# A change to a kernel

A Trainium2 kernel in raw Bass. Each change is traced through the code before it is run; then its result is given, and at the end why.

## The inputs

The reference program's inputs, by name, type and shape:

~~~text
x: float32 [32, 32, 512]
cond_128: float32 [32, 128]
fside_S_0: float32 [32]
L0_cond_weight: float32 [32, 8, 9]
L0_cond_c_weight: float32 [32, 128]
L0_ffn_w_gate: float32 [8, 170, 64]
L0_ffn_w_up: float32 [8, 170, 64]
L0_ffn_w_down: float32 [8, 64, 170]
L1_cond_W0: float32 [128, 128]
L1_cond_b0: float32 [128]
L1_cond_W1: float32 [128, 128]
L1_cond_b1: float32 [128]
L1_cond_W2: float32 [128, 8]
L1_cond_b2: float32 [8]
L1_cond_weight: float32 [8, 32, 32, 1]
L1_cond_bias_k: float32 [8, 32]
L1_ffn_gate_w: float32 [32, 512]
L1_ffn_expert_w: float32 [32, 512, 512]
L1_ffn_expert_b: float32 [32, 512]
~~~

## The kernel

This version passes the check below. Parts that the changes do not touch are left out, as marked.

~~~python
import concourse.bass as bass
from concourse import mybir
from contextlib import ExitStack
F32 = mybir.dt.float32
F32R = mybir.dt.float32r
BF16 = mybir.dt.bfloat16
I32 = mybir.dt.int32
U32 = mybir.dt.uint32
ALU = mybir.AluOpType
ACT = mybir.ActivationFunctionType
AX = mybir.AxisListType
P = 128
NB, CH, D = 32, 32, 512
TOK = NB * CH
NT = TOK // P
NPT = P // CH
R = D // P
TAPS = 9
QW = P + 2
OCT = 8
IN8, HID8, OUT8 = D // OCT, 170, D // OCT
OB = P // OCT
HC = -(-HID8 // OB)
HALF = TOK // 2
TPH = NT // 2
BW = HC * IN8
KC = 8
E = 32
DC = D // P
U = 8
NW = 2 * U
EARLY, MIDDLE = 3, 12
LAG = 5
XU = 2
G0 = E // U - 1
CHUNKS = TOK // P
XMAX = 16
PADROW = 1 << 20
C_ID, C_IO, C_MK, C_TRI, C_THR, C_ONE = 0, 128, 160, 164, 196, 204
CF_W = C_ONE + P
B_UP, B_ONE = 0, P
CB_W = 2 * P
def build_adaln_ffn(nc, a):
    ctx = ExitStack()
    with ctx:
        def dram(name, shape, dt):
            return nc.dram_tensor(name, shape, dt, kind="Internal").ap()
# ... lines 48 to 56 left out
        def put(name, shape, dt, at):
            return nc.alloc_sbuf_tensor_at(name, shape, dt, offset=at)
        def own(name, shape, dt):
            n = 4 if dt != BF16 else 2
            for s in shape[1:]:
                n *= s
            return put(name, shape, dt, region(n))
# ... lines 64 to 66 left out
            def put(self, name, shape, dt):
                n = 4 if dt != BF16 else 2
                for s in shape[1:]:
                    n *= s
                t = put(name, shape, dt, self.at)
                self.at += -(-n // 32) * 32
                assert self.at <= self.end, name
                return t
        MB = R * HC * P * 4
        YB = R * TOK * 4
        r_w = region(EARLY * DC * D * 4)
# ... lines 78 to 88 left out
        r_t = region(4 * D * 4)
# ... lines 90 to 94 left out
        su = Cursor(r_h, 2 * HC * HALF * 4)
        xp = su.put("xp", [P, NB, QW], F32)
        base = su.put("base", [P, 3, BW], F32)
        wc = su.put("wc", [P, 3, P], F32)
        cb = su.put("cb", [P, NB, CH], F32)
        diag = su.put("diag", [NB, NB, CH], F32)
        sel = su.put("sel", [NB, NT, P], F32)
        perm = su.put("perm", [P, OCT, P], BF16)
        wrep = su.put("wrep", [P, CH, KC], F32)
        prod = su.put("prod", [P, CH, KC], F32)
        w0s = su.put("w0s", [P, P], F32)
        w1s = su.put("w1s", [P, P], F32)
        cond, h1, h2 = (su.put(n, [P, NB], F32) for n in ("cond", "h1", "h2"))
        cwt, aggt = (su.put(n, [P, CH], F32) for n in ("cwt", "aggt"))
        asum = su.put("asum", [P, 3], F32)
        w2s, bkr = (su.put(n, [P, KC], F32) for n in ("w2s", "bkr"))
        tern = put("tern", [P, 3, BW], BF16, r_t)
        low = put("low", [P, BW], F32, r_t + 3 * BW * 2)
        convt = put("convt", [P, 2, R, P], F32, r_yr)
        ex = Cursor(r_w, EARLY * DC * D * 4 + 2 * MB + 2 * YB + 2 * HC * HALF * 4 + HC * D * 4)
        wbuf = [ex.put(f"wbuf{i}", [P, DC, D], F32) for i in range(NW)]
        yg = [ex.put(f"yg{i}", [P, D], F32) for i in range(U)]
        xT = [ex.put(f"xT{i}", [P, DC, P], F32) for i in range(2)]
        res = [ex.put(f"res{i}", [P, D], F32) for i in range(U)]
        cf = own("cf", [P, CF_W], F32)
        cbf = own("cbf", [P, CB_W], BF16)
        eb = own("eb", [E, D], F32)
        bd = own("bd", [P, NT, P], F32)
        gwt = own("gwt", [P, DC, E], F32)
        rec = own("rec", [P, NT, 2, 4], I32)
        rect = own("rect", [P, U, 4], I32)
        amat = own("amat", [P, NT, E], BF16)
        b01 = own("b01", [P, 2], F32)
        rows = own("rows", [1, CH + KC], F32)
        att = own("att", [NB, KC], F32)
        sm = own("sm", [NB, 4], F32)
        attx = own("attx", [P, NT, KC], F32)
# ... lines 132 to 150 left out
        before = own("before", [E, XMAX], F32)
        lst = own("lst", [1, 2 * XMAX + 1 + XMAX], F32)
        todo = own("todo", [1, 2 * XMAX + 1], I32)
        bank = [ctx.enter_context(nc.psum_tensor(f"bank{i}", [P, 512], F32)) for i in range(8)]
        CONV = bank[0:2]
        CBB = bank[2:4]
        PG, PU = bank[2:4], bank[5:7]
        PD = (bank[4], bank[7])
        G, UU, DN = bank[0:2], bank[2:4], bank[5:7]
        BY, BT = bank[4], bank[7]
        XT, RS = bank[0:2], bank[2:4]
        def LG(j):
            return DN[0] if j == TPH - 1 else G[0]
        def PS(j):
            return DN[0] if j in (TPH - 2, TPH - 1) else UU[0]
        def sem(name):
            return ctx.enter_context(nc.semaphore(name))
        consts_in, conds_in, base_in, rest_in = (sem(s) for s in ("consts_in", "conds_in", "base_in", "rest_in"))
        xp_in = [sem(f"xp_in{g}") for g in range(NT)]
        acc_in = sem("acc_in")
        pads_in = sem("pads_in")
        w_in = [sem(f"w_in{b}") for b in range(NW)]
        dve_chain, act_chain = sem("dve_chain"), sem("act_chain")
        ctx_mm, diag_done, cb_mm, cb_done = (sem(s) for s in ("ctx_mm", "diag_done", "cb_mm", "cb_done"))
        h1_mm, h1_done, h2_mm, h2_done = (sem(s) for s in ("h1_mm", "h1_done", "h2_mm", "h2_done"))
        att_mm, att_max, att_exp, att_done = (sem(s) for s in ("att_mm", "att_max", "att_exp", "att_done"))
        attx_mm, attx_done, bd_done = (sem(s) for s in ("attx_mm", "attx_done", "bd_done"))
        asum_done, scale_mm, tern_done = (sem(s) for s in ("asum_done", "scale_mm", "tern_done"))
        pg_mm, pg_done, pu_mm, pu_done, pd_mm, pd_done = (sem(s) for s in ("pg_mm", "pg_done", "pu_mm", "pu_done", "pd_mm", "pd_done"))
        conv_mm, convt_done, y0hi_done, y0lo_done = (sem(s) for s in ("conv_mm", "convt_done", "y0hi_done", "y0lo_done"))
# ... lines 181 to 196 left out
        iota = cf[:, C_IO:C_IO + E]
        bmask = cf[:, C_MK:C_MK + NPT]
        ones = cf[:, C_ONE:C_ONE + P]
        NCONST, NCOND, NREST = 5, 11, 5
        block = ctx.enter_context(nc.Block())
        def down_parts(g):
            return () if g < 2 else (g - 2,) if g < NT - 1 else range(NT - 3, OCT)
        @block.sync
        def _(sp):
            sp.dma_start(cond[:], a["condT"]).then_inc(conds_in, 16)
            sp.dma_start(cwt[:], a["cwT"]).then_inc(conds_in, 16)
            sp.dma_start(rows[:], a["rows"]).then_inc(conds_in, 16)
            sp.dma_start(cf[:], a["cf"]).then_inc(consts_in, 16)
            sp.dma_start(xp[:, 0:NPT], a["xp"][:, 0:NPT]).then_inc(xp_in[0], 16)
            sp.dma_start(base[:], a["base"]).then_inc(base_in, 16)
            for g in range(1, NT):
                sp.dma_start(xp[:, NPT * g:NPT * (g + 1)], a["xp"][:, NPT * g:NPT * (g + 1)]).then_inc(xp_in[g], 16)
            sp.dma_start(acc[:], a["x"].rearrange("(j p) d -> p j d", p=P)).then_inc(acc_in, 16)
            sp.dma_start(slots.rearrange("(c p e) w -> p c (e w)", p=P, e=E),
                         a["pads"].unsqueeze(1).to_broadcast([P, CHUNKS + 1, 4 * E])).then_inc(pads_in, 16)
            def load_w(e, b):
                for h_ in range(2):
                    sp.dma_start(wbuf[b][:, 2 * h_:2 * h_ + 2],
                                 a["w"][bass.ds(e, 1), :, 2 * h_:2 * h_ + 2].rearrange("a p c d -> p (a c) d")).then_inc(w_in[b], 16)
            def load_rec(chunk, e, b):
                sp.dma_start(rect[:, b], slots_v[bass.ds(chunk, 1), :, bass.ds(e, 1), :].rearrange("c p e w -> (c p) (e w)")).then_inc(rec_in[b], 16)
            for t in range(EARLY):
                load_w(t, t)
            def store_y(j):
                sp.wait_ge(y_done, j + 1)
                sp.dma_start(y_tab[P * j:P * (j + 1)], yv[:, j % 2]).then_inc(y_stored[j % 2], 16)
# ... lines 228 to 283 left out
        def _(pool):
            for g in range(NT):
                pool.wait_ge(y0hi_done, g + 1)
                nc.gpsimd.tensor_tensor(y0lo[:, :, P * g:P * (g + 1)], convt[:, g % 2], y0hi[:, :, P * g:P * (g + 1)].bitcast(F32), ALU.subtract).then_inc(y0lo_done, 1)
            pool.wait_ge(pads_in, 16)
            pool.wait_ge(rest_in, NREST * 16)
            for j in range(NT):
                pool.wait_ge(slots_done, j + 1)
                for k in range(2):
                    pool.indirect_dma_start(out=slots, out_offset=bass.IndirectOffsetOnAxis(ap=sid[:, j, k:k + 1], axis=0),
                                            in_=rec[:, j, k], in_offset=None).then_inc(recs_out, 16)
            pool.wait_ge(d_mm, NT)
            for b in range(U):
                nc.gpsimd.memset(yg[b][:], 0.0).then_inc(yg_zero, 1)
            pool.wait_ge(yg_zero, U)
            for i in range(2):
                pool.wait_ge(y_stored[i], NT // 2 * 16)
            last_token, last_row = pool.to_reg(TOK - 1), pool.to_reg(TOK + P - 1)
            def gather(n, b, used=None):
                pool.wait_ge(rec_in[b], n * 16)
                if used is not None:
                    pool.wait_ge(xt_mm, used)
                pool.sem_inc(pool_steps, 1)
                pool.indirect_dma_start(out=yg[b][:], out_offset=None, in_=y_tab,
                                        in_offset=bass.IndirectOffsetOnAxis(ap=rect[:, b, 0:1].bitcast(U32), axis=0),
                                        bounds_check=last_token, oob_is_err=False).then_inc(yg_in[b], 16)
            def scatter(t, b):
                pool.wait_ge(res_done, t + 1)
                if not (isinstance(t, int) and t == 0):
                    pool.wait_ge(res_out, t * 16)
                pool.sem_inc(pool_steps, 1)
                pool.indirect_dma_start(out=a["out"], out_offset=bass.IndirectOffsetOnAxis(ap=rect[:, b, 1:2].bitcast(U32), axis=0),
                                        in_=res[b][:], in_offset=None, compute_op=ALU.add,
                                        bounds_check=last_row).then_inc(res_out, 16)
            for t in range(U):
                gather(1, t)
                if t == LAG:
                    pool.wait_ge(out_base, 16 * (NT + 1))
                if t >= LAG:
                    scatter(t - LAG, t - LAG)
            with pool.Fori(0, G0) as g:
                for u in range(U):
                    gather(g + 2, u, g * U + (u + 1))
                    scatter(g * U + (U + u - LAG), (u - LAG) % U)
            for u in range(XU):
                gather(G0 + 2, u, E + u - U + 1)
                scatter(E + u - LAG, (u - LAG) % U)
            for t in range(E + XU - LAG, E + XU):
                scatter(t, t % U)
            pool.wait_ge(todo_done, 1)
            bodies = pool.value_load(todo[0:1, 2 * XMAX:2 * XMAX + 1], min_val=0, max_val=XMAX // XU - 1)
            with pool.If(bodies > 0):
                with pool.Fori(1, bodies + 1) as g:
                    for u in range(XU):
                        gather(g + (G0 + 2), u, g * XU + (E + u - XU + 1))
                    for u in range(XU):
                        scatter(g * XU + (E + u), u)
        @block.scalar
        def _(act):
            chain = [0]
            def link(ins):
                chain[0] += 1
                ins.then_inc(act_chain, 1)
                act.wait_ge(act_chain, chain[0])
            for t, k in ((b01, "b01"), (w0s, "w0"), (w1s, "w1"), (w2s, "w2"), (sel, "sel"), (wrep, "wrep"), (bkr, "bkr"), (gwt, "gwT")):
                act.dma_start(t[:], a[k]).then_inc(conds_in, 16)
            for t, k in ((perm, "perm"), (cbf, "cb")):
                act.dma_start(t[:], a[k].bitcast(BF16)).then_inc(consts_in, 16)
            for t, k in ((wc, "wc"), (eb, "eb")):
                act.dma_start(t[:], a[k]).then_inc(consts_in, 16)
            act.dma_start(rec[:], a["rec"]).then_inc(rest_in, 16 * NREST)
            for hm, bcol, h, hd in ((h1_mm, 0, h1, h1_done), (h2_mm, 1, h2, h2_done)):
                act.wait_ge(hm, 1)
                nc.scalar.activation(h[:], BY[:, NB * bcol:NB * (bcol + 1)], ACT.Gelu, bias=b01[:, bcol:bcol + 1]).then_inc(hd, 1)
                if bcol == 0:
                    act.wait_ge(base_in, 16)
                    for m in range(3):
                        if m:
                            act.wait_ge(asum_done, m)
                        nc.scalar.activation(low[:], base[:, m], ACT.Abs, accum_out=asum[:, m:m + 1]).then_inc(asum_done, 1)
                    act.wait_ge(cb_mm, 1)
                    for h_ in range(2):
                        nc.scalar.activation(cb[:].rearrange("p n c -> p (n c)")[:, 512 * h_:512 * (h_ + 1)], CBB[h_][:], ACT.Copy).then_inc(cb_done, 1)
            act.wait_ge(att_max, 1)
            nc.scalar.activation(att[:], BY[0:NB, 64:64 + KC], ACT.Exp, bias=sm[:, 1:2], accum_out=sm[:, 2:3]).then_inc(att_exp, 1)
            def conv_hi(g):
                act.wait_ge(convt_done, g + 1)
                nc.scalar.activation(y0hi[:, :, P * g:P * (g + 1)], convt[:, g % 2], ACT.Copy).then_inc(y0hi_done, 1)
            def gate_table(k):
                act.wait_ge(pg_mm, k + 1)
                for h_ in range(2):
                    v = nc.scalar.activation(mg[:, 2 * h_:2 * h_ + 2, :, OB * k:OB * (k + 1)],
                                             PG[h_][:, 0:BW // 2].rearrange("p (r c o) -> p r c o", r=2, o=OB), ACT.Copy)
                v.then_inc(pg_done, 1)
            def down_table(k):
                act.wait_ge(pd_mm, k + 1)
                for h_, (c0, c1) in enumerate(((0, 6), (6, HC))):
                    v = nc.scalar.activation(md[:, c0:c1, OUT8 * k:OUT8 * (k + 1)],
                                             PD[h_][:, 0:(c1 - c0) * OUT8].rearrange("p (c o) -> p c o", o=OUT8), ACT.Copy)
                v.then_inc(pd_done, 1)
            for g in range(NT):
                conv_hi(g)
                gate_table(g)
                for k in down_parts(g):
                    down_table(k)
                if g == 1:
                    act.wait_ge(attx_mm, 1)
                    nc.scalar.activation(attx[:].rearrange("p g k -> p (g k)"), BT[:, 64:64 + NT * KC], ACT.Copy).then_inc(attx_done, 1)
            def silu(n):
                act.wait_ge(g_mm, n + 1)
                if n >= 2:
                    act.wait_ge(h_done, n - 1)
                nc.scalar.activation(stmp[:, n % 2], G[n % 2][:], ACT.Silu, scale=wsc[:, 0:1]).then_inc(silu_done, 1)
            def hid_hi(n):
                act.wait_ge(h_done, n + 1)
                nc.scalar.activation(hhi[:, n % HC], htmp[:, n % 2], ACT.Copy).then_inc(hhi_done, 1)
            def y_evac(j):
                act.wait_ge(y_mm, j + 1)
                if j == 0:
                    act.wait_ge(y0lo_done, NT)
                if j >= 2:
                    act.wait_ge(y_stored[j % 2], j // 2 * 16)
                    act.wait_ge(yt_mm, j - 1)
                nc.scalar.activation(yv[:, j % 2], BY[:], ACT.Identity, bias=aggb[:, j:j + 1]).then_inc(y_done, 1)
# ... lines 408 to 412 left out
            def weight_tanh(j):
                act.wait_ge(gap_done, j + 1)
                nc.scalar.activation(th[:], gap[:], ACT.Tanh, scale=0.5).then_inc(th_done, 1)
            act.wait_ge(tern_done, 3)
            for half in range(2):
                for c in range(HC):
                    n = half * HC + c
                    silu(n)
                    if c >= 1:
                        hid_hi(n - 1)
                    if half == 1:
                        if c == 0:
                            y_evac(TPH - 1)
                        if c == 3:
# ... lines 427 to 462 left out
        def _(dve):
            chain = [0]
            def link(ins):
                chain[0] += 1
                ins.then_inc(dve_chain, 1)
                dve.wait_ge(dve_chain, chain[0])
            dve.wait_ge(consts_in, NCONST * 16)
            dve.wait_ge(ctx_mm, 1)
            nc.vector.tensor_tensor(diag[:], BT[0:NB, 0:CH].unsqueeze(1).to_broadcast([NB, NB, CH]),
                                    ident[0:NB, 0:NB].unsqueeze(2).to_broadcast([NB, NB, CH]), ALU.mult).then_inc(diag_done, 1)
            dve.wait_ge(scale_mm, 1)
            nc.vector.tensor_scalar(wsc[:], BT[:, 32:35], 1.0 / (OCT * HID8 * IN8), None, ALU.mult).then_inc(dve_chain, 1)
            chain[0] += 1
            dve.wait_ge(dve_chain, chain[0])
            nc.vector.tensor_scalar(thr[:], wsc[:], 0.5, None, ALU.mult).then_inc(dve_chain, 1)
            nc.vector.tensor_scalar(nthr[:], wsc[:], -0.5, None, ALU.mult).then_inc(dve_chain, 1)
            nc.vector.tensor_tensor(sud[:], wsc[:, 1:2], wsc[:, 2:3], ALU.mult).then_inc(dve_chain, 1)
            chain[0] += 3
            dve.wait_ge(dve_chain, chain[0])
            def quantize(m):
                link(nc.vector.tensor_scalar(low[:], base[:, m], nthr[:, m:m + 1], None, ALU.is_lt))
                nc.vector.scalar_tensor_tensor(tern[:, m], base[:, m], thr[:, m:m + 1], low[:], ALU.is_gt, ALU.subtract).then_inc(tern_done, 1)
                dve.wait_ge(tern_done, m + 1)
            def conv_evac(g):
                dve.wait_ge(conv_mm, g + 1)
                if g == 0:
                    dve.wait_ge(cb_done, 2)
                if g >= 2:
                    dve.wait_ge(y0hi_done, g - 1)
                    dve.wait_ge(y0lo_done, g - 1)
                nc.vector.tensor_tensor(convt[:, g % 2].rearrange("p r (n c) -> p r n c", c=CH),
                                        CONV[g % 2][:].rearrange("p (n r c) -> p r n c", n=NPT, c=CH),
                                        cb[:, NPT * g:NPT * (g + 1)].unsqueeze(1).to_broadcast([P, R, NPT, CH]), ALU.add).then_inc(convt_done, 1)
            def up_table(k):
                dve.wait_ge(pu_mm, k + 1)
                for h_ in range(2):
                    v = nc.vector.tensor_copy(mu[:, 2 * h_:2 * h_ + 2, :, OB * k:OB * (k + 1)],
                                              PU[h_][:, 0:BW // 2].rearrange("p (r c o) -> p r c o", r=2, o=OB))
                v.then_inc(pu_done, 1)
            quantize(0)
            quantize(1)
            for g in range(NT):
                conv_evac(g)
                up_table(g)
                if g == 0:
                    quantize(2)
                    dve.wait_ge(att_mm, 1)
                    link(nc.vector.reduce_max(sm[:, 0:1], BY[0:NB, 64:64 + KC], axis=AX.X))
                    nc.vector.tensor_scalar(sm[:, 1:2], sm[:, 0:1], -1.0, None, ALU.mult).then_inc(att_max, 1)
                    dve.wait_ge(att_exp, 1)
                    link(nc.vector.reciprocal(sm[:, 3:4], sm[:, 2:3]))
                    nc.vector.tensor_scalar(att[:], att[:], sm[:, 3:4], None, ALU.mult).then_inc(att_done, 1)
                if g == 1:
                    dve.wait_ge(attx_done, 1)
                    link(nc.vector.tensor_tensor(prod[:, 0:NT, :], attx[:], bkr[:].unsqueeze(1).to_broadcast([P, NT, KC]), ALU.mult))
                    link(nc.vector.tensor_reduce(aggb[:], prod[:, 0:NT, :], AX.X, ALU.add))
                if g >= 1:
                    for t in ((g - 1, NT - 1) if g == NT - 1 else (g - 1,)):
                        link(nc.vector.tensor_tensor(prod[:], wrep[:], attx[:, t].unsqueeze(1).to_broadcast([P, CH, KC]), ALU.mult))
                        link(nc.vector.tensor_reduce(aggt[:], prod[:], AX.X, ALU.add))
                        link(nc.vector.tensor_tensor(bd[:, t].rearrange("p (b o) -> p b o", b=NPT),
                                                     aggt[:].unsqueeze(1).to_broadcast([P, NPT, CH]),
                                                     bmask.unsqueeze(2).to_broadcast([P, NPT, CH]), ALU.mult))
            def hidden(n):
                dve.wait_ge(silu_done, n + 1)
                dve.wait_ge(u_mm, n + 1)
                if n >= 2:
                    dve.wait_ge(hhi_done, n - 1)
                    dve.wait_ge(hlo_done, n - 1)
                nc.vector.tensor_tensor(htmp[:, n % 2], UU[n % 2][:], stmp[:, n % 2], ALU.mult).then_inc(h_done, 1)
            def hid_lo(n):
                dve.wait_ge(hhi_done, n + 1)
                nc.vector.tensor_tensor(hlo[:, n % HC], htmp[:, n % 2], hhi[:, n % HC].bitcast(F32), ALU.subtract).then_inc(hlo_done, 1)
# ... lines 536 to 562 left out
            def add_bias(j):
                dve.wait_ge(eb_mm, j + 1)
                nc.vector.tensor_tensor(acc[:, j], acc[:, j], BT[:], ALU.add).then_inc(acc2_done, 1)
            dve.wait_ge(rest_in, NREST * 16)
            for half in range(2):
                for c in range(HC):
                    n = half * HC + c
                    hidden(n)
                    if c >= 1:
                        hid_lo(n - 1)
                    if half == 1:
                        if c == 2:
                            place(TPH - 2)
                        if c == 3:
# ... lines 577 to 644 left out
        @block.tensor
        def _(pe):
            mm = nc.tensor.matmul
            pe.wait_ge(conds_in, NCOND * 16)
            pe.wait_ge(consts_in, NCONST * 16)
            mm(BT[0:NB, 0:CH], cond[:], cwt[:], start=True, stop=False)
            mm(BT[0:NB, 0:CH], ones[0:1, 0:NB], rows[:, 0:CH], start=False, stop=True).then_inc(ctx_mm, 1)
            mm(BY[:, 0:NB], w0s[:], cond[:], start=True, stop=True).then_inc(h1_mm, 1)
            pe.wait_ge(diag_done, 1)
            for h_ in range(2):
                v = mm(CBB[h_][:], ones[0:NB, :], diag[:].rearrange("b n c -> b (n c)")[:, 512 * h_:512 * (h_ + 1)], start=True, stop=True)
            v.then_inc(cb_mm, 1)
            def conv(g):
                pe.wait_ge(xp_in[g], 16)
                if g >= 2:
                    pe.wait_ge(convt_done, g - 1)
                for b in range(NPT):
                    for s in range(3):
                        v = mm(CONV[g % 2][:, P * b:P * (b + 1)], xp[:, NPT * g + b, s:s + P], wc[:, s], start=(s == 0), stop=(s == 2))
                v.then_inc(conv_mm, 1)
            def table(k, m, banks, made, used):
                if k >= 1:
                    pe.wait_ge(used, k)
                cut = BW // 2 if m < 2 else 6 * OUT8
                for h_, (c0, c1) in enumerate(((0, cut), (cut, BW))):
                    v = mm(banks[h_][:, 0:c1 - c0], perm[:, k], tern[:, m, c0:c1], start=True, stop=True)
                v.then_inc(made, 1)
            pe.wait_ge(asum_done, 3)
            mm(BT[:, 32:35], ones, asum[:], start=True, stop=True).then_inc(scale_mm, 1)
            pe.wait_ge(h1_done, 1)
            mm(BY[:, NB:2 * NB], w1s[:], h1[:], start=True, stop=True).then_inc(h2_mm, 1)
            conv(0)
            pe.wait_ge(h2_done, 1)
            mm(BY[0:NB, 64:64 + KC], h2[:], w2s[:], start=True, stop=False)
            mm(BY[0:NB, 64:64 + KC], ones[0:1, 0:NB], rows[:, CH:CH + KC], start=False, stop=True).then_inc(att_mm, 1)
            pe.wait_ge(cb_done, 2)
            for g in range(NT):
                if g >= 1:
                    conv(g)
                if g == 0:
                    pe.wait_ge(tern_done, 2)
                table(g, 0, PG, pg_mm, pg_done)
                table(g, 1, PU, pu_mm, pu_done)
                if g == 1:
                    pe.wait_ge(att_done, 1)
                    for t in range(NT):
                        v = mm(BT[:, 64 + KC * t:64 + KC * (t + 1)], sel[:, t], att[:], start=True, stop=True)
                    v.then_inc(attx_mm, 1)
                if g == 2:
                    pe.wait_ge(attx_done, 1)
                    pe.wait_ge(tern_done, 3)
                for k in down_parts(g):
                    table(k, 2, PD, pd_mm, pd_done)
            pe.wait_ge(pg_done, OCT)
            pe.wait_ge(pu_done, OCT)
            def hidden(n, half):
                c = n % HC
                if n % HC == 0:
                    pe.wait_ge(y0hi_done, (half + 1) * TPH)
                    pe.wait_ge(y0lo_done, (half + 1) * TPH)
                for banks, tab, used, made in ((G, mg, silu_done, g_mm), (UU, mu, h_done, u_mm)):
                    if n >= 2:
                        pe.wait_ge(used, n - 1)
                    for r in range(R):
                        for part, y in enumerate((y0hi, y0lo)):
                            v = mm(banks[n % 2][:], tab[:, r, c], y[:, r, HALF * half:HALF * (half + 1)],
                                   start=(r == 0 and part == 0), stop=(r == R - 1 and part == 1))
                    v.then_inc(made, 1)
# ... lines 713 to 718 left out
            def bank_read():
                if issued["yt"]:
                    pe.wait_ge(yt_done, issued["yt"])
                if issued["bias"]:
                    pe.wait_ge(acc2_done, issued["bias"])
# ... lines 724 to 746 left out
                nc.tensor.transpose(PS(j)[0:E, 64:64 + P], comb[:], ident).then_inc(pos_mm, 1)
            def bias(j):
                pe.wait_ge(combt_done, j + 1)
                bank_read()
                mm(BT[:], combT[:], eb[:], start=True, stop=True).then_inc(eb_mm, 1)
                issued["bias"] += 1
            L = TPH - 1
# ... lines 754 to 776 left out
            for half in range(2):
                for c in range(HC):
                    if half == 1 and c == 1:
                        pe.wait_ge(choice_done, TPH - 1)
                    hidden(half * HC + c, half)
                    if half == 1 and c in beside_hidden:
                        step, tile = beside_hidden[c]
                        step(tile)
                pe.wait_ge(pd_done, OCT)
                for t in range(TPH):
                    down(half * TPH + t)
# ... lines 788 to 845 left out
def layouts(i):
# ... lines 847 to 850 left out
    xp = np.zeros((R, CH, NB, QW), f)
# ... lines 852 to 856 left out
    wc = np.zeros((R, CH, 3, R, CH), f)
# ... lines 858 to 866 left out
    def hidden_pad(w, axis):
        shape = list(w.shape)
        shape[axis] = HC * OB
        p = np.zeros(shape, f)
        p[tuple(slice(0, n) for n in w.shape)] = w
        return p
    base = np.zeros((P, 3, BW), f)
# ... lines 874 to 876 left out
    w = hidden_pad(i["L0_ffn_w_down"], 2).reshape(OCT, OUT8, HC, OB)
    base[:, 2] = w.transpose(0, 3, 2, 1).reshape(P, BW)
    out["base"] = base
    out["condT"] = i["cond_128"].T
    out["cwT"] = i["L0_cond_c_weight"].T
    out["rows"] = np.concatenate([i["fside_S_0"], i["L1_cond_b2"]])[None]
    out["b01"] = np.stack([i["L1_cond_b0"], i["L1_cond_b1"]], 1)
    out["w0"], out["w1"], out["w2"] = i["L1_cond_W0"], i["L1_cond_W1"], i["L1_cond_W2"]
    out["wrep"] = np.tile(i["L1_cond_weight"][..., 0].transpose(2, 1, 0), (NPT, 1, 1))
    out["bkr"] = np.tile(i["L1_cond_bias_k"].T, (NPT, 1))
    out["gwT"] = i["L1_ffn_gate_w"].T.reshape(DC, P, E).transpose(1, 0, 2)
    out["w"] = i["L1_ffn_expert_w"].reshape(E, D, DC, P).transpose(0, 3, 2, 1)
    out["eb"] = i["L1_ffn_expert_b"]
    def bf16_bits(v):
        return (np.ascontiguousarray(v).view(np.uint32) >> 16).astype(np.uint16)
    sel = np.zeros((NB, NT, P), f)
    for b in range(NB):
        sel[b, b // NPT, b % NPT * CH:(b % NPT + 1) * CH] = 1
    out["sel"] = sel
    S = np.zeros((OCT, OCT, OCT), f)
    S[0, 0, 0] = 1
    for n in range(1, OCT):
        S[0, n, n] = S[n, 0, n] = 1
        S[n, n, 0] = -1
# ... lines 901 to 904 left out
    perm = np.zeros((OCT, OB, OCT, OCT, OB), f)
    for j in range(OCT):
        for n in range(OCT):
            for k in range(OCT):
                for d in range(OB):
                    perm[j, d, k, n, d] = S[j, n, k]
    out["perm"] = bf16_bits(perm.reshape(P, OCT, P))
    cf = np.zeros((P, CF_W), f)
    cf[:, C_ID:C_ID + P] = np.eye(P)
    cf[:, C_IO:C_IO + E] = np.arange(E)
# ... lines 915 to 918 left out
    out["cf"] = cf
    cb = np.ones((P, CB_W), f)
    cb[:, B_UP:B_UP + P] = np.triu(np.ones((P, P)), 1)
    out["cb"] = bf16_bits(cb)
    rec = np.zeros((P, NT, 2, 4), np.int32)
    tok = np.arange(TOK).reshape(NT, P).T
    rec[:, :, :, 0] = tok[:, :, None]
    rec[:, :, :, 1] = tok[:, :, None]
    out["rec"] = rec
    pads = np.zeros((P, E, 4), np.int32)
    pads[:, :, 0] = PADROW
    pads[:, :, 1] = TOK + np.arange(P)[:, None]
    out["pads"] = pads.reshape(P, E * 4)
    return {k: np.ascontiguousarray(v) for k, v in out.items()}
def kernel(**inputs):
# ... lines 934 to 938 left out
    a = {k: nc.dram_tensor(f"in_{k}", v.shape, mybir.dt.from_np(v.dtype), kind="ExternalInput").ap() for k, v in arrays.items()}
    a["out"] = nc.dram_tensor("out", (TOK + P, D), F32, kind="ExternalOutput").ap()
# ... lines 941 to 944 left out
~~~

## The check

Each version is built for the chip and then run in the instruction-level simulator with its race detector on. The run must end, and the outputs must be finite and agree with the reference within bounds. A version can fail by a data race, a semaphore race, a deadlock, NaN or inf, wrong values, a read of memory that it has not written, or a refusal by the build. The simulator fills memory that was never written with NaN and refuses most reads of bytes that still belong to an earlier tile.

## Change 1, to the kernel above

~~~diff
--- before.py
+++ after.py
@@ -40,6 +40,18 @@
 CF_W = C_ONE + P
 B_UP, B_ONE = 0, P
 CB_W = 2 * P
+GROUPS = {
+    "nets": (("cond", NB), ("cwt", CH), ("w0", P), ("w1", P), ("w2", KC), ("b01", 2), ("rows", CH + KC)),
+    "mix": (("perm", OCT * P // 2), ("wrep", CH * KC), ("bkr", KC)),
+    "kept": (("cbf", CB_W // 2), ("gwt", DC * E), ("rec", NT * 2 * 4)),
+}
+NETS, MIX, KEPT = (sum(w for _, w in GROUPS[g]) for g in ("nets", "mix", "kept"))
+def split(ap, group):
+    out, at = [], 0
+    for _, w in GROUPS[group]:
+        out.append(ap[:, at:at + w])
+        at += w
+    return out
 def build_adaln_ffn(nc, a):
     ctx = ExitStack()
     with ctx:
@@ -96,20 +108,22 @@
         xp = su.put("xp", [P, NB, QW], F32)
         base = su.put("base", [P, 3, BW], F32)
         wc = su.put("wc", [P, 3, P], F32)
+        nets = su.put("nets", [P, NETS], F32)
         cb = su.put("cb", [P, NB, CH], F32)
         diag = su.put("diag", [NB, NB, CH], F32)
         sel = su.put("sel", [NB, NT, P], F32)
-        perm = su.put("perm", [P, OCT, P], BF16)
-        wrep = su.put("wrep", [P, CH, KC], F32)
-        prod = su.put("prod", [P, CH, KC], F32)
-        w0s = su.put("w0s", [P, P], F32)
-        w1s = su.put("w1s", [P, P], F32)
-        cond, h1, h2 = (su.put(n, [P, NB], F32) for n in ("cond", "h1", "h2"))
-        cwt, aggt = (su.put(n, [P, CH], F32) for n in ("cwt", "aggt"))
+        cond, cwt, w0s, w1s, w2s, b01, rows = split(nets[:], "nets")
+        h1, h2 = (su.put(n, [P, NB], F32) for n in ("h1", "h2"))
         asum = su.put("asum", [P, 3], F32)
-        w2s, bkr = (su.put(n, [P, KC], F32) for n in ("w2s", "bkr"))
-        tern = put("tern", [P, 3, BW], BF16, r_t)
-        low = put("low", [P, BW], F32, r_t + 3 * BW * 2)
+        low = put("low", [P, BW], F32, r_t)
+        sw = Cursor(r_w, EARLY * DC * D * 4)
+        tern = sw.put("tern", [P, 3, BW], BF16)
+        mix = sw.put("mix", [P, MIX], F32)
+        perm, wrep, bkr = split(mix[:], "mix")
+        perm = perm.bitcast(BF16).rearrange("p (k o) -> p k o", k=OCT)
+        wrep = wrep.rearrange("p (o k) -> p o k", k=KC)
+        prod = sw.put("prod", [P, CH, KC], F32)
+        aggt = sw.put("aggt", [P, CH], F32)
         convt = put("convt", [P, 2, R, P], F32, r_yr)
         ex = Cursor(r_w, EARLY * DC * D * 4 + 2 * MB + 2 * YB + 2 * HC * HALF * 4 + HC * D * 4)
         wbuf = [ex.put(f"wbuf{i}", [P, DC, D], F32) for i in range(NW)]
@@ -117,15 +131,15 @@
         xT = [ex.put(f"xT{i}", [P, DC, P], F32) for i in range(2)]
         res = [ex.put(f"res{i}", [P, D], F32) for i in range(U)]
         cf = own("cf", [P, CF_W], F32)
-        cbf = own("cbf", [P, CB_W], BF16)
+        kept = own("kept", [P, KEPT], F32)
+        cbf, gwt, rec = split(kept[:], "kept")
+        cbf = cbf.bitcast(BF16)
+        gwt = gwt.rearrange("p (c e) -> p c e", e=E)
+        rec = rec.bitcast(I32).rearrange("p (j k w) -> p j k w", k=2, w=4)
         eb = own("eb", [E, D], F32)
         bd = own("bd", [P, NT, P], F32)
-        gwt = own("gwt", [P, DC, E], F32)
-        rec = own("rec", [P, NT, 2, 4], I32)
         rect = own("rect", [P, U, 4], I32)
         amat = own("amat", [P, NT, E], BF16)
-        b01 = own("b01", [P, 2], F32)
-        rows = own("rows", [1, CH + KC], F32)
         att = own("att", [NB, KC], F32)
         sm = own("sm", [NB, 4], F32)
         attx = own("attx", [P, NT, KC], F32)
@@ -165,8 +179,10 @@
             return DN[0] if j in (TPH - 2, TPH - 1) else UU[0]
         def sem(name):
             return ctx.enter_context(nc.semaphore(name))
-        consts_in, conds_in, base_in, rest_in = (sem(s) for s in ("consts_in", "conds_in", "base_in", "rest_in"))
-        xp_in = [sem(f"xp_in{g}") for g in range(NT)]
+        wc_in, cf_in, nets_in, mix_in, sel_in, kept_in, eb_in, base_in = (
+            sem(s) for s in ("wc_in", "cf_in", "nets_in", "mix_in", "sel_in", "kept_in", "eb_in", "base_in"))
+        XPG = (0, 1, 2, 4, 8)
+        xp_in = [sem(f"xp_in{g}") for g in range(len(XPG) - 1)]
         acc_in = sem("acc_in")
         pads_in = sem("pads_in")
         w_in = [sem(f"w_in{b}") for b in range(NW)]
@@ -174,7 +190,7 @@
         ctx_mm, diag_done, cb_mm, cb_done = (sem(s) for s in ("ctx_mm", "diag_done", "cb_mm", "cb_done"))
         h1_mm, h1_done, h2_mm, h2_done = (sem(s) for s in ("h1_mm", "h1_done", "h2_mm", "h2_done"))
         att_mm, att_max, att_exp, att_done = (sem(s) for s in ("att_mm", "att_max", "att_exp", "att_done"))
-        attx_mm, attx_done, bd_done = (sem(s) for s in ("attx_mm", "attx_done", "bd_done"))
+        attx_mm, attx_done, mix_done = (sem(s) for s in ("attx_mm", "attx_done", "mix_done"))
         asum_done, scale_mm, tern_done = (sem(s) for s in ("asum_done", "scale_mm", "tern_done"))
         pg_mm, pg_done, pu_mm, pu_done, pd_mm, pd_done = (sem(s) for s in ("pg_mm", "pg_done", "pu_mm", "pu_done", "pd_mm", "pd_done"))
         conv_mm, convt_done, y0hi_done, y0lo_done = (sem(s) for s in ("conv_mm", "convt_done", "y0hi_done", "y0lo_done"))
@@ -197,20 +213,17 @@
         iota = cf[:, C_IO:C_IO + E]
         bmask = cf[:, C_MK:C_MK + NPT]
         ones = cf[:, C_ONE:C_ONE + P]
-        NCONST, NCOND, NREST = 5, 11, 5
         block = ctx.enter_context(nc.Block())
-        def down_parts(g):
-            return () if g < 2 else (g - 2,) if g < NT - 1 else range(NT - 3, OCT)
         @block.sync
         def _(sp):
-            sp.dma_start(cond[:], a["condT"]).then_inc(conds_in, 16)
-            sp.dma_start(cwt[:], a["cwT"]).then_inc(conds_in, 16)
-            sp.dma_start(rows[:], a["rows"]).then_inc(conds_in, 16)
-            sp.dma_start(cf[:], a["cf"]).then_inc(consts_in, 16)
-            sp.dma_start(xp[:, 0:NPT], a["xp"][:, 0:NPT]).then_inc(xp_in[0], 16)
-            sp.dma_start(base[:], a["base"]).then_inc(base_in, 16)
-            for g in range(1, NT):
-                sp.dma_start(xp[:, NPT * g:NPT * (g + 1)], a["xp"][:, NPT * g:NPT * (g + 1)]).then_inc(xp_in[g], 16)
+            sp.dma_start(wc[:], a["wc"]).then_inc(wc_in, 16)
+            for n, (g0, g1) in enumerate(zip(XPG, XPG[1:])):
+                sp.dma_start(xp[:, NPT * g0:NPT * g1], a["xp"][:, NPT * g0:NPT * g1]).then_inc(xp_in[n], 16)
+                if n == 0:
+                    sp.dma_start(base[:], a["base"]).then_inc(base_in, 16)
+            sp.dma_start(sel[:], a["sel"]).then_inc(sel_in, 16)
+            sp.dma_start(kept[:], a["kept"]).then_inc(kept_in, 16)
+            sp.dma_start(eb[:], a["eb"]).then_inc(eb_in, 16)
             sp.dma_start(acc[:], a["x"].rearrange("(j p) d -> p j d", p=P)).then_inc(acc_in, 16)
             sp.dma_start(slots.rearrange("(c p e) w -> p c (e w)", p=P, e=E),
                          a["pads"].unsqueeze(1).to_broadcast([P, CHUNKS + 1, 4 * E])).then_inc(pads_in, 16)
@@ -220,6 +233,8 @@
                                  a["w"][bass.ds(e, 1), :, 2 * h_:2 * h_ + 2].rearrange("a p c d -> p (a c) d")).then_inc(w_in[b], 16)
             def load_rec(chunk, e, b):
                 sp.dma_start(rect[:, b], slots_v[bass.ds(chunk, 1), :, bass.ds(e, 1), :].rearrange("c p e w -> (c p) (e w)")).then_inc(rec_in[b], 16)
+            sp.wait_ge(pd_mm, OCT)
+            sp.wait_ge(mix_done, NT)
             for t in range(EARLY):
                 load_w(t, t)
             def store_y(j):
@@ -286,7 +301,7 @@
                 pool.wait_ge(y0hi_done, g + 1)
                 nc.gpsimd.tensor_tensor(y0lo[:, :, P * g:P * (g + 1)], convt[:, g % 2], y0hi[:, :, P * g:P * (g + 1)].bitcast(F32), ALU.subtract).then_inc(y0lo_done, 1)
             pool.wait_ge(pads_in, 16)
-            pool.wait_ge(rest_in, NREST * 16)
+            pool.wait_ge(kept_in, 16)
             for j in range(NT):
                 pool.wait_ge(slots_done, j + 1)
                 for k in range(2):
@@ -345,27 +360,21 @@
                 chain[0] += 1
                 ins.then_inc(act_chain, 1)
                 act.wait_ge(act_chain, chain[0])
-            for t, k in ((b01, "b01"), (w0s, "w0"), (w1s, "w1"), (w2s, "w2"), (sel, "sel"), (wrep, "wrep"), (bkr, "bkr"), (gwt, "gwT")):
-                act.dma_start(t[:], a[k]).then_inc(conds_in, 16)
-            for t, k in ((perm, "perm"), (cbf, "cb")):
-                act.dma_start(t[:], a[k].bitcast(BF16)).then_inc(consts_in, 16)
-            for t, k in ((wc, "wc"), (eb, "eb")):
-                act.dma_start(t[:], a[k]).then_inc(consts_in, 16)
-            act.dma_start(rec[:], a["rec"]).then_inc(rest_in, 16 * NREST)
+            act.dma_start(nets[:], a["nets"]).then_inc(nets_in, 16)
+            act.dma_start(cf[:], a["cf"]).then_inc(cf_in, 16)
+            act.dma_start(mix[:], a["mix"]).then_inc(mix_in, 16)
+            act.wait_ge(base_in, 16)
+            for m in range(3):
+                if m:
+                    act.wait_ge(asum_done, m)
+                nc.scalar.activation(low[:], base[:, m], ACT.Abs, accum_out=asum[:, m:m + 1]).then_inc(asum_done, 1)
             for hm, bcol, h, hd in ((h1_mm, 0, h1, h1_done), (h2_mm, 1, h2, h2_done)):
                 act.wait_ge(hm, 1)
                 nc.scalar.activation(h[:], BY[:, NB * bcol:NB * (bcol + 1)], ACT.Gelu, bias=b01[:, bcol:bcol + 1]).then_inc(hd, 1)
                 if bcol == 0:
-                    act.wait_ge(base_in, 16)
-                    for m in range(3):
-                        if m:
-                            act.wait_ge(asum_done, m)
-                        nc.scalar.activation(low[:], base[:, m], ACT.Abs, accum_out=asum[:, m:m + 1]).then_inc(asum_done, 1)
                     act.wait_ge(cb_mm, 1)
                     for h_ in range(2):
                         nc.scalar.activation(cb[:].rearrange("p n c -> p (n c)")[:, 512 * h_:512 * (h_ + 1)], CBB[h_][:], ACT.Copy).then_inc(cb_done, 1)
-            act.wait_ge(att_max, 1)
-            nc.scalar.activation(att[:], BY[0:NB, 64:64 + KC], ACT.Exp, bias=sm[:, 1:2], accum_out=sm[:, 2:3]).then_inc(att_exp, 1)
             def conv_hi(g):
                 act.wait_ge(convt_done, g + 1)
                 nc.scalar.activation(y0hi[:, :, P * g:P * (g + 1)], convt[:, g % 2], ACT.Copy).then_inc(y0hi_done, 1)
@@ -381,12 +390,17 @@
                     v = nc.scalar.activation(md[:, c0:c1, OUT8 * k:OUT8 * (k + 1)],
                                              PD[h_][:, 0:(c1 - c0) * OUT8].rearrange("p (c o) -> p c o", o=OUT8), ACT.Copy)
                 v.then_inc(pd_done, 1)
+            conv_hi(0)
             for g in range(NT):
-                conv_hi(g)
                 gate_table(g)
-                for k in down_parts(g):
-                    down_table(k)
+                if g == 0:
+                    conv_hi(1)
+                if g + 2 < NT:
+                    conv_hi(g + 2)
                 if g == 1:
+                    act.wait_ge(att_max, 1)
+                    nc.scalar.activation(att[:], BY[0:NB, 64:64 + KC], ACT.Exp, bias=sm[:, 1:2], accum_out=sm[:, 2:3]).then_inc(att_exp, 1)
+                if g == 4:
                     act.wait_ge(attx_mm, 1)
                     nc.scalar.activation(attx[:].rearrange("p g k -> p (g k)"), BT[:, 64:64 + NT * KC], ACT.Copy).then_inc(attx_done, 1)
             def silu(n):
@@ -420,6 +434,8 @@
                     silu(n)
                     if c >= 1:
                         hid_hi(n - 1)
+                    if half == 0 and 1 <= c <= OCT:
+                        down_table(c - 1)
                     if half == 1:
                         if c == 0:
                             y_evac(TPH - 1)
@@ -466,7 +482,7 @@
                 chain[0] += 1
                 ins.then_inc(dve_chain, 1)
                 dve.wait_ge(dve_chain, chain[0])
-            dve.wait_ge(consts_in, NCONST * 16)
+            dve.wait_ge(cf_in, 16)
             dve.wait_ge(ctx_mm, 1)
             nc.vector.tensor_tensor(diag[:], BT[0:NB, 0:CH].unsqueeze(1).to_broadcast([NB, NB, CH]),
                                     ident[0:NB, 0:NB].unsqueeze(2).to_broadcast([NB, NB, CH]), ALU.mult).then_inc(diag_done, 1)
@@ -499,30 +515,36 @@
                     v = nc.vector.tensor_copy(mu[:, 2 * h_:2 * h_ + 2, :, OB * k:OB * (k + 1)],
                                               PU[h_][:, 0:BW // 2].rearrange("p (r c o) -> p r c o", r=2, o=OB))
                 v.then_inc(pu_done, 1)
+            def mixed_kernel(t):
+                link(nc.vector.tensor_tensor(prod[:], wrep, attx[:, t].unsqueeze(1).to_broadcast([P, CH, KC]), ALU.mult))
+                link(nc.vector.tensor_reduce(aggt[:], prod[:], AX.X, ALU.add))
+                nc.vector.tensor_tensor(bd[:, t].rearrange("p (b o) -> p b o", b=NPT),
+                                        aggt[:].unsqueeze(1).to_broadcast([P, NPT, CH]),
+                                        bmask.unsqueeze(2).to_broadcast([P, NPT, CH]), ALU.mult).then_inc(mix_done, 1)
+                dve.wait_ge(mix_done, t + 1)
             quantize(0)
+            conv_evac(0)
             quantize(1)
+            conv_evac(1)
             for g in range(NT):
-                conv_evac(g)
                 up_table(g)
+                if g + 2 < NT:
+                    conv_evac(g + 2)
                 if g == 0:
                     quantize(2)
+                if g == 1:
                     dve.wait_ge(att_mm, 1)
                     link(nc.vector.reduce_max(sm[:, 0:1], BY[0:NB, 64:64 + KC], axis=AX.X))
                     nc.vector.tensor_scalar(sm[:, 1:2], sm[:, 0:1], -1.0, None, ALU.mult).then_inc(att_max, 1)
+                if g == 2:
                     dve.wait_ge(att_exp, 1)
                     link(nc.vector.reciprocal(sm[:, 3:4], sm[:, 2:3]))
                     nc.vector.tensor_scalar(att[:], att[:], sm[:, 3:4], None, ALU.mult).then_inc(att_done, 1)
-                if g == 1:
+                if g == NT - 1:
                     dve.wait_ge(attx_done, 1)
-                    link(nc.vector.tensor_tensor(prod[:, 0:NT, :], attx[:], bkr[:].unsqueeze(1).to_broadcast([P, NT, KC]), ALU.mult))
+                    dve.wait_ge(mix_in, 16)
+                    link(nc.vector.tensor_tensor(prod[:, 0:NT, :], attx[:], bkr.unsqueeze(1).to_broadcast([P, NT, KC]), ALU.mult))
                     link(nc.vector.tensor_reduce(aggb[:], prod[:, 0:NT, :], AX.X, ALU.add))
-                if g >= 1:
-                    for t in ((g - 1, NT - 1) if g == NT - 1 else (g - 1,)):
-                        link(nc.vector.tensor_tensor(prod[:], wrep[:], attx[:, t].unsqueeze(1).to_broadcast([P, CH, KC]), ALU.mult))
-                        link(nc.vector.tensor_reduce(aggt[:], prod[:], AX.X, ALU.add))
-                        link(nc.vector.tensor_tensor(bd[:, t].rearrange("p (b o) -> p b o", b=NPT),
-                                                     aggt[:].unsqueeze(1).to_broadcast([P, NPT, CH]),
-                                                     bmask.unsqueeze(2).to_broadcast([P, NPT, CH]), ALU.mult))
             def hidden(n):
                 dve.wait_ge(silu_done, n + 1)
                 dve.wait_ge(u_mm, n + 1)
@@ -563,13 +585,15 @@
             def add_bias(j):
                 dve.wait_ge(eb_mm, j + 1)
                 nc.vector.tensor_tensor(acc[:, j], acc[:, j], BT[:], ALU.add).then_inc(acc2_done, 1)
-            dve.wait_ge(rest_in, NREST * 16)
+            dve.wait_ge(kept_in, 16)
             for half in range(2):
                 for c in range(HC):
                     n = half * HC + c
                     hidden(n)
                     if c >= 1:
                         hid_lo(n - 1)
+                    if half == 0 and 1 <= c <= NT:
+                        mixed_kernel(c - 1)
                     if half == 1:
                         if c == 2:
                             place(TPH - 2)
@@ -645,17 +669,9 @@
         @block.tensor
         def _(pe):
             mm = nc.tensor.matmul
-            pe.wait_ge(conds_in, NCOND * 16)
-            pe.wait_ge(consts_in, NCONST * 16)
-            mm(BT[0:NB, 0:CH], cond[:], cwt[:], start=True, stop=False)
-            mm(BT[0:NB, 0:CH], ones[0:1, 0:NB], rows[:, 0:CH], start=False, stop=True).then_inc(ctx_mm, 1)
-            mm(BY[:, 0:NB], w0s[:], cond[:], start=True, stop=True).then_inc(h1_mm, 1)
-            pe.wait_ge(diag_done, 1)
-            for h_ in range(2):
-                v = mm(CBB[h_][:], ones[0:NB, :], diag[:].rearrange("b n c -> b (n c)")[:, 512 * h_:512 * (h_ + 1)], start=True, stop=True)
-            v.then_inc(cb_mm, 1)
             def conv(g):
-                pe.wait_ge(xp_in[g], 16)
+                if g in XPG:
+                    pe.wait_ge(xp_in[XPG.index(g)], 16)
                 if g >= 2:
                     pe.wait_ge(convt_done, g - 1)
                 for b in range(NPT):
@@ -669,32 +685,43 @@
                 for h_, (c0, c1) in enumerate(((0, cut), (cut, BW))):
                     v = mm(banks[h_][:, 0:c1 - c0], perm[:, k], tern[:, m, c0:c1], start=True, stop=True)
                 v.then_inc(made, 1)
+            pe.wait_ge(wc_in, 16)
+            conv(0)
+            pe.wait_ge(nets_in, 16)
+            pe.wait_ge(cf_in, 16)
+            mm(BT[0:NB, 0:CH], cond, cwt, start=True, stop=False)
+            mm(BT[0:NB, 0:CH], ones[0:1, 0:NB], rows[0:1, 0:CH], start=False, stop=True).then_inc(ctx_mm, 1)
+            mm(BY[:, 0:NB], w0s, cond, start=True, stop=True).then_inc(h1_mm, 1)
+            conv(1)
+            pe.wait_ge(diag_done, 1)
             pe.wait_ge(asum_done, 3)
             mm(BT[:, 32:35], ones, asum[:], start=True, stop=True).then_inc(scale_mm, 1)
+            for h_ in range(2):
+                v = mm(CBB[h_][:], ones[0:NB, :], diag[:].rearrange("b n c -> b (n c)")[:, 512 * h_:512 * (h_ + 1)], start=True, stop=True)
+            v.then_inc(cb_mm, 1)
             pe.wait_ge(h1_done, 1)
-            mm(BY[:, NB:2 * NB], w1s[:], h1[:], start=True, stop=True).then_inc(h2_mm, 1)
-            conv(0)
-            pe.wait_ge(h2_done, 1)
-            mm(BY[0:NB, 64:64 + KC], h2[:], w2s[:], start=True, stop=False)
-            mm(BY[0:NB, 64:64 + KC], ones[0:1, 0:NB], rows[:, CH:CH + KC], start=False, stop=True).then_inc(att_mm, 1)
+            mm(BY[:, NB:2 * NB], w1s, h1[:], start=True, stop=True).then_inc(h2_mm, 1)
             pe.wait_ge(cb_done, 2)
+            pe.wait_ge(mix_in, 16)
             for g in range(NT):
-                if g >= 1:
-                    conv(g)
+                if g == 0:
+                    pe.wait_ge(tern_done, 1)
+                table(g, 0, PG, pg_mm, pg_done)
+                if g + 2 < NT:
+                    conv(g + 2)
                 if g == 0:
                     pe.wait_ge(tern_done, 2)
-                table(g, 0, PG, pg_mm, pg_done)
                 table(g, 1, PU, pu_mm, pu_done)
-                if g == 1:
+                if g == 0:
+                    pe.wait_ge(h2_done, 1)
+                    mm(BY[0:NB, 64:64 + KC], h2[:], w2s, start=True, stop=False)
+                    mm(BY[0:NB, 64:64 + KC], ones[0:1, 0:NB], rows[0:1, CH:CH + KC], start=False, stop=True).then_inc(att_mm, 1)
+                if g == 3:
+                    pe.wait_ge(sel_in, 16)
                     pe.wait_ge(att_done, 1)
                     for t in range(NT):
                         v = mm(BT[:, 64 + KC * t:64 + KC * (t + 1)], sel[:, t], att[:], start=True, stop=True)
                     v.then_inc(attx_mm, 1)
-                if g == 2:
-                    pe.wait_ge(attx_done, 1)
-                    pe.wait_ge(tern_done, 3)
-                for k in down_parts(g):
-                    table(k, 2, PD, pd_mm, pd_done)
             pe.wait_ge(pg_done, OCT)
             pe.wait_ge(pu_done, OCT)
             def hidden(n, half):
@@ -747,6 +774,8 @@
                 nc.tensor.transpose(PS(j)[0:E, 64:64 + P], comb[:], ident).then_inc(pos_mm, 1)
             def bias(j):
                 pe.wait_ge(combt_done, j + 1)
+                if j == 0:
+                    pe.wait_ge(eb_in, 16)
                 bank_read()
                 mm(BT[:], combT[:], eb[:], start=True, stop=True).then_inc(eb_mm, 1)
                 issued["bias"] += 1
@@ -779,6 +808,11 @@
                     if half == 1 and c == 1:
                         pe.wait_ge(choice_done, TPH - 1)
                     hidden(half * HC + c, half)
+                    if half == 0 and c < OCT:
+                        if c == 0:
+                            pe.wait_ge(attx_done, 1)
+                            pe.wait_ge(tern_done, 3)
+                        table(c, 2, PD, pd_mm, pd_done)
                     if half == 1 and c in beside_hidden:
                         step, tile = beside_hidden[c]
                         step(tile)
@@ -877,18 +911,18 @@
     w = hidden_pad(i["L0_ffn_w_down"], 2).reshape(OCT, OUT8, HC, OB)
     base[:, 2] = w.transpose(0, 3, 2, 1).reshape(P, BW)
     out["base"] = base
-    out["condT"] = i["cond_128"].T
-    out["cwT"] = i["L0_cond_c_weight"].T
-    out["rows"] = np.concatenate([i["fside_S_0"], i["L1_cond_b2"]])[None]
-    out["b01"] = np.stack([i["L1_cond_b0"], i["L1_cond_b1"]], 1)
-    out["w0"], out["w1"], out["w2"] = i["L1_cond_W0"], i["L1_cond_W1"], i["L1_cond_W2"]
-    out["wrep"] = np.tile(i["L1_cond_weight"][..., 0].transpose(2, 1, 0), (NPT, 1, 1))
-    out["bkr"] = np.tile(i["L1_cond_bias_k"].T, (NPT, 1))
-    out["gwT"] = i["L1_ffn_gate_w"].T.reshape(DC, P, E).transpose(1, 0, 2)
+    o = {"cond": i["cond_128"].T, "cwt": i["L0_cond_c_weight"].T}
+    o["rows"] = np.zeros((P, CH + KC), f)
+    o["rows"][0] = np.concatenate([i["fside_S_0"], i["L1_cond_b2"]])
+    o["b01"] = np.stack([i["L1_cond_b0"], i["L1_cond_b1"]], 1)
+    o["w0"], o["w1"], o["w2"] = i["L1_cond_W0"], i["L1_cond_W1"], i["L1_cond_W2"]
+    o["wrep"] = np.tile(i["L1_cond_weight"][..., 0].transpose(2, 1, 0), (NPT, 1, 1))
+    o["bkr"] = np.tile(i["L1_cond_bias_k"].T, (NPT, 1))
+    o["gwt"] = i["L1_ffn_gate_w"].T.reshape(DC, P, E).transpose(1, 0, 2)
     out["w"] = i["L1_ffn_expert_w"].reshape(E, D, DC, P).transpose(0, 3, 2, 1)
     out["eb"] = i["L1_ffn_expert_b"]
     def bf16_bits(v):
-        return (np.ascontiguousarray(v).view(np.uint32) >> 16).astype(np.uint16)
+        return (np.ascontiguousarray(v).view(np.uint32) >> 16).astype(np.uint16).reshape(P, -1).view(f)
     sel = np.zeros((NB, NT, P), f)
     for b in range(NB):
         sel[b, b // NPT, b % NPT * CH:(b % NPT + 1) * CH] = 1
@@ -908,7 +942,7 @@
             for k in range(OCT):
                 for d in range(OB):
                     perm[j, d, k, n, d] = S[j, n, k]
-    out["perm"] = bf16_bits(perm.reshape(P, OCT, P))
+    o["perm"] = bf16_bits(perm.reshape(P, OCT, P))
     cf = np.zeros((P, CF_W), f)
     cf[:, C_ID:C_ID + P] = np.eye(P)
     cf[:, C_IO:C_IO + E] = np.arange(E)
@@ -919,12 +953,14 @@
     out["cf"] = cf
     cb = np.ones((P, CB_W), f)
     cb[:, B_UP:B_UP + P] = np.triu(np.ones((P, P)), 1)
-    out["cb"] = bf16_bits(cb)
+    o["cbf"] = bf16_bits(cb)
     rec = np.zeros((P, NT, 2, 4), np.int32)
     tok = np.arange(TOK).reshape(NT, P).T
     rec[:, :, :, 0] = tok[:, :, None]
     rec[:, :, :, 1] = tok[:, :, None]
-    out["rec"] = rec
+    o["rec"] = rec.view(f)
+    for group, parts in GROUPS.items():
+        out[group] = np.concatenate([np.ascontiguousarray(o[n]).reshape(P, w) for n, w in parts], 1)
     pads = np.zeros((P, E, 4), np.int32)
     pads[:, :, 0] = PADROW
     pads[:, :, 1] = TOK + np.arange(P)[:, None]
~~~

### Trace

1. Hunks in order.
- `GROUPS`, `split`: widths nets 370, mix 776, kept 320 words.
- SBUF: `nets` joins `su`. `tern`, `mix`, `prod`, `aggt` move to a cursor on `r_w`, and `low` moves to the start of `r_t`. `kept` holds `cbf`, `gwt`, `rec`.
- Semaphores: per-load ones replace `conds_in`, `consts_in`, `rest_in`. Four `xp_in` replace eight, and `mix_done` replaces `bd_done`.
- SP: new load order, and early `load_w` waits on `pd_mm` and `mix_done`.
- Pool: waits on `kept_in`.
- ACT: Abs sums first, `conv_hi` runs two ahead, exp at g=1, attx at g=4, `down_table` in half 0.
- DVE: evacuation two ahead, `mixed_kernel` in half 0.
- PE: `conv(0)` first, conv two ahead, down tables beside `hidden`, `eb_in` in `bias`.
- Host arrays are packed.

2. Does the space fit? `su` has 2*11*512*4 = 45056 bytes. It holds xp 16640, base 8448, wc 1536, nets 1504 (1480 rounded up), cb 4096, diag 4096, sel 4096, h1 and h2 256, asum 32. The total is 40704, which is under by 4352. `sw` has 24576 and holds tern 4224, mix 3104 (97*32), prod 1024, aggt 128, or 8480. `low` takes 2816 of 8192. The `own` total shrinks. Space is fine.

3. Do the packed columns match the slices? `split(nets[:], "nets")` unpacks cond, cwt, w0, w1, w2, b01, rows, the order of the dict. mix and kept match too. perm is 1024 uint16 per row, viewed as 512 floats and bitcast back to 1024 BF16 as [8,128]. rec is 8*2*4 = 64 words viewed as float and bitcast to I32, and a DMA of equal dtype does not convert. `rows[0:1, ...]` starts at partition 0, as does `ones[0:1]`. BF16 views start at word offset 0, so they are aligned. The size-changing bitcast of a column slice depends on the builder, which the printed lines do not show; the Trainium skill does not say.

4. Who still uses `su` bytes when `hhi`, presumably in `r_h`, is first written? `hid_hi(0)` waits `h_done` 1, and DVE `hidden(0)` waits `u_mm` 1. PE has by then finished every conv (xp, wc), the sel matmuls and the w1s and w2s reads. DVE has done `conv_evac(7)` (cb) and `quantize(2)` (base). `mixed_kernel` still runs in half 0, reading wrep and attx and writing prod, aggt and bd. wrep, prod and aggt now lie in `r_w`, attx and bd are `own`, and bmask is in cf. Nothing live remains under `r_h`. The DMAs into `su` are each waited on: wc_in, xp_in, base_in, nets_in, sel_in.

5. Can `load_w(0..2)` overwrite live `sw` bytes? SP runs `sp.wait_ge(pd_mm, OCT)` and `sp.wait_ge(mix_done, NT)` first. pd_mm 8 is the last read of perm and tern. mix_done 8 comes from the bd write that reads aggt, and follows linked reads of prod and wrep. The bkr read at g=7 is earlier and linked. Those two waits order all of it.

6. `low` and `stmp`/`htmp` in `r_t`: the last `low` read is in `quantize(2)`, and ACT keeps `act.wait_ge(tern_done, 3)` before `silu`. DVE itself waited `tern_done` 3 too. Abs writes of `low` by ACT precede DVE's through `asum_done` 3, then `scale_mm`.

7. Startup order. PE: conv(0) on bank 0, ctx into bank 7, h1 into bank 4, conv(1) on bank 1, then diag_done, asum_done 3, scale into bank 7. DVE read bank 7 for diag before diag_done, so scale does not collide. DVE then reads columns 32:35 after scale_mm, and the next PE write of bank 7 is at g=3 behind att_done. CBB is in banks 2 and 3, evacuated by ACT, and PG table(0) follows `cb_done` 2. ACT's Abs needs only base_in, so there is no cycle. b01 lands before h1_mm, since PE waited nets_in.

8. Does the two-ahead loop deadlock?
- g=0: PE needs tern_done 1 (quantize(0)), then conv(2) needs convt_done 1, which needs cb_done 2, already met. tern_done 2 comes after conv_evac(0). DVE `conv_evac(1)` has conv_mm 2. `up_table(0)` gets pu_mm 1. `conv_evac(2)` needs conv_mm 3, y0hi 1, y0lo 1, which `conv_hi(0)` and Pool give. ACT does gate_table(0), conv_hi(1), conv_hi(2). PE att waits h2_done, met.
- g=1: PE conv(3) needs convt_done 2. DVE up_table(1), conv_evac(3) (y0hi 2), att_mm, att_max. ACT gate_table(1), conv_hi(3), then exp. PE table(2,0) needs only pg_done 2, given before exp.
- g=2: DVE conv_evac(4) needs y0hi 3, already done, then att_done. g=3: PE needs pg_done 3, which ACT gives after exp, then att_done.
- g=4: ACT conv_hi(6) needs conv_evac(6), which needs y0hi 5, given at ACT's g=2. attx_mm came at g=3.
- g=7: DVE attx_done is met. The loop drains.

9. Buffers in that loop: conv(g) waits convt_done g-1, so bank g%2 was read by evac(g-2). convt slot g%2 waits y0hi and y0lo g-1, so both readers of g-2 are done. `xp_in`: groups 0, 1, 2-3, 4-7; conv(2) and conv(4) wait indices 2 and 3, and conv(3) and conv(5..7) follow on PE.

10. Half 0 with PD in banks 4 and 7. Before table(0,2), PE waits `attx_done` 1 (bank 7 read) and, through att_done, the max and exp reads of bank 4. table(k,2) waits pd_done k. Trip c=4: PE hidden(4), then table(4) needs pd_done 4 from ACT down_table(3), which follows silu(4) (g_mm 5, given in hidden(4)) and hid_hi(3) (h_done 4, from DVE hidden(3)). DVE hidden(4) needs silu_done 5, before the down_table. No cycle. The last: table(7) at c=7, down_table(7) at c=8, then PE waits pd_done 8. G in banks 0 and 1 is free, since pu_done 8 follows conv_evac(7) on DVE; UU has pg_done 8.

11. bd readers are left out. mixed_kernel(7) is at c=8, with a wait on mix_done before hidden(9) and hid_lo(9), hid_lo(10) in the same DVE order. Any reader after h_done or hlo_done of the last chunks is ordered; the exact wait is not printed. mixed_kernel reuses prod and aggt only after the mix_done wait.

12. kept and eb: DVE waits `kept_in` before hidden(0), and PE waits h_done from n=2, so gwt and cbf on PE in later phases are covered. Pool waits itself. eb: `bias(0)` waits eb_in; combt_done j+1 implies j counts up from 0. cf reads on DVE wait `cf_in`; DVE's mix reads wait `mix_in`; PE waits both.

13. No fault was traced. The riskiest access is the early weight DMA over tern, mix and prod, closed by `sp.wait_ge(pd_mm, OCT)` and `sp.wait_ge(mix_done, NT)`. What remains is the bitcast of slices and the unseen reader of bd. The forecast is that it passes.

Verdict before the run: it passes the check (chance of passing: 82 in 100).

### Result

The version passed the check.

## Why change 1 passed

A near version failed with a data race:

~~~text
RaceCondition: Single-core race (core 0)
READ(y0hi_51) without proper synchronization with prior op WRITE(y0hi_51) which is Activation instruction #15, but this READ is only synchronized with Activation instructions through #14.
Prior Instruction I-1025 : ACT Activation wait:S[convt_done]>=2 out=[dt.float32r@y0hi_51_set+128:[[4096, 128], [1024, 4], [1, 128]]] in=[dt.float32@convt_76_set+512:[[1024, 128], [1, 512]], 0, 1, 0] func=ActivationFunctionType.Copy  update:S[y0hi_done]++1
[cut]
~~~

From that version to this one:

~~~diff
--- before.py
+++ after.py
@@ -391,8 +391,9 @@
                                              PD[h_][:, 0:(c1 - c0) * OUT8].rearrange("p (c o) -> p c o", o=OUT8), ACT.Copy)
                 v.then_inc(pd_done, 1)
+            conv_hi(0)
             for g in range(NT):
-                if g < 2:
-                    conv_hi(g)
                 gate_table(g)
+                if g == 0:
+                    conv_hi(1)
                 if g + 2 < NT:
                     conv_hi(g + 2)
~~~

`y0hi_done` is a bare count: Pool takes value g + 1 to mean that tiles 0 to g are written. The easiest place to break this was the start of ACT's look-ahead. The passing version issues `conv_hi(0)` before the loop, then `gate_table(0)`, `conv_hi(1)`, `conv_hi(2)`, `gate_table(1)`, `conv_hi(3)`. The line `if g == 0: conv_hi(1)`, placed before `conv_hi(g + 2)`, keeps the order ascending, so the second increment belongs to tile 1.

In the near version `if g < 2: conv_hi(g)` stood at the top of each trip, which gave the order 0, 2, 1, 3. Its second increment came from `conv_hi(2)`. The prior write in the message waits for `convt_done` >= 2 and writes at `+128`, so it is `conv_hi(1)`, instruction #15. The read is ordered only through #14, which is then `conv_hi(2)`. The message does not name the reader. It is likely Pool's subtract at g = 1, after `pool.wait_ge(y0hi_done, g + 1)`. By the code, `conv_evac(3)` had the same weakness, since `y0hi_done` 2 no longer proved that `convt` slot 1 had been read.

The kernel before the change called `conv_hi(g)` once per trip, in ascending order. The deciding rule comes from the code and is confirmed by the message.

The trace in hindsight. The forecast was right. Steps 8 and 9 come nearest to deciding it. Step 8 lists ACT's order as `conv_hi(1)`, `conv_hi(2)`, `conv_hi(3)`, and step 9 frees `convt` slots by the count. Neither asks whether count g + 1 identifies tile g, and Pool's own wait before its read of `y0hi` is never tested, so the near version's fault is only implicitly excluded.

Recounted: `su` is 40704 of 45056 bytes, `sw` is 8480.

Step 3 left the bitcast of column slices open; the pass settles that for the build and the simulator. Step 4 presumed the place of `hhi`, and step 11 rested on left-out readers of `bd`. The pass reports no race there; neither was run on a chip.

To carry over. When a loop is rewritten to issue producers ahead, write out the issue order of the first trips and check that each value of a counting semaphore still comes from the tile its waiters assume.
